# A change to a kernel

A Trainium2 kernel in raw Bass. Each change is traced through the code before it is run; then its result is given, and at the end why.

## The inputs

From the reference program:

~~~python
kernel_name = 'mk_decoder_postln_d4_seqx_r8_6c4b97'
~~~

The reference program's inputs, by name, type and shape:

~~~text
x: float32 [128, 64, 128]
ctx_1024: float32 [128, 64, 128]
itok_Bx1xSx1_0_63: int32 [128, 1, 64, 1]
mask_BxS2_ik0: int32 [128, 64]
L0_attn_wq: float32 [128, 128]
L0_attn_wk: float32 [128, 128]
L0_attn_wv: float32 [128, 128]
L0_attn_wo: float32 [128, 128]
L0_xattn_q_norm_w: float32 [8]
L0_xattn_k_norm_w: float32 [8]
L0_xattn_proj_w: float32 [128, 128]
L0_xattn_proj_b: float32 [128]
L0_ffn_router_weight: float32 [128, 8]
L0_ffn_w1: float32 [8, 128, 352]
L0_ffn_w2: float32 [8, 176, 128]
L1_attn_Wq: float32 [1024, 128]
L1_attn_Wk: float32 [256, 128]
L1_attn_Wv: float32 [256, 128]
L1_attn_Wo: float32 [128, 1024]
L1_xattn_Wq: float32 [128, 128]
L1_xattn_bq: float32 [128]
L1_xattn_Wk: float32 [128, 128]
L1_xattn_bk: float32 [128]
L1_xattn_Wv: float32 [128, 128]
L1_xattn_bv: float32 [128]
L1_xattn_Wo: float32 [128, 128]
L1_xattn_bo: float32 [128]
L1_ffn_in_proj_w: float32 [384, 128]
L1_ffn_in_proj_b: float32 [384]
L1_ffn_out_proj_w: float32 [128, 128]
L1_ffn_out_proj_b: float32 [128]
L1_ffn_ln1_g: float32 [128]
L1_ffn_ln1_b: float32 [128]
L1_ffn_ln2_g: float32 [128]
L1_ffn_ln2_b: float32 [128]
L1_ffn_w_group: float32 [128, 4]
L1_ffn_b_group: float32 [4]
L1_ffn_w_expert: float32 [4, 128, 2]
L1_ffn_b_expert: float32 [4, 2]
L1_ffn_w1: float32 [8, 128, 256]
L1_ffn_b1: float32 [8, 256]
L1_ffn_w2: float32 [8, 256, 128]
L1_ffn_b2: float32 [8, 128]
L2_attn_Wq: float32 [128, 128]
L2_attn_bq: float32 [128]
L2_attn_Wk: float32 [128, 128]
L2_attn_bk: float32 [128]
L2_attn_Wv: float32 [128, 128]
L2_attn_bv: float32 [128]
L2_attn_Wo: float32 [128, 128]
L2_attn_bo: float32 [128]
L2_xattn_Wq: float32 [128, 128]
L2_xattn_bq: float32 [128]
L2_xattn_Wk: float32 [128, 128]
L2_xattn_bk: float32 [128]
L2_xattn_Wv: float32 [128, 128]
L2_xattn_bv: float32 [128]
L2_xattn_Wo: float32 [128, 128]
L2_xattn_bo: float32 [128]
L2_ffn_ln_scale: float32 [128]
L2_ffn_ln_bias: float32 [128]
L2_ffn_attn_w: float32 [128, 128]
L2_ffn_attn_b: float32 [128]
L2_ffn_gate_w: float32 [8, 128]
L2_ffn_w1: float32 [8, 128, 512]
L2_ffn_b1: float32 [8, 512]
L2_ffn_w2: float32 [8, 512, 128]
L2_ffn_b2: float32 [8, 128]
L2_ffn_next_w: float32 [128, 128]
L2_ffn_next_b: float32 [128]
L3_attn_norm1_w: float32 [128]
L3_attn_Wx: float32 [128, 128]
L3_attn_Wy: float32 [128, 128]
L3_attn_conv_w: float32 [4, 128]
L3_attn_conv_b: float32 [128]
L3_attn_Wi: float32 [128, 128]
L3_attn_Wa: float32 [128, 128]
L3_attn_lam: float32 [128]
L3_attn_Wo: float32 [128, 128]
L3_attn_norm2_w: float32 [128]
L3_attn_Wg: float32 [128, 512]
L3_attn_Wu: float32 [128, 512]
L3_attn_Wd: float32 [512, 128]
L3_xattn_ln_q_w: float32 [128]
L3_xattn_ln_q_b: float32 [128]
L3_xattn_w_q: float32 [128, 128]
L3_xattn_b_q: float32 [128]
L3_xattn_ln_k_w: float32 [128]
L3_xattn_ln_k_b: float32 [128]
L3_xattn_w_k: float32 [128, 128]
L3_xattn_b_k: float32 [128]
L3_xattn_ln_v_w: float32 [128]
L3_xattn_ln_v_b: float32 [128]
L3_xattn_w_v: float32 [128, 128]
L3_xattn_b_v: float32 [128]
L3_xattn_ln_o_w: float32 [128]
L3_xattn_ln_o_b: float32 [128]
L3_xattn_w_o: float32 [128, 128]
L3_xattn_b_o: float32 [128]
L3_ffn_W_r: float32 [128, 128]
L3_ffn_W_k: float32 [128, 128]
L3_ffn_W_v: float32 [128, 128]
L3_ffn_mu_r: float32 [128]
L3_ffn_mu_k: float32 [128]
~~~

## The kernel

This version passes the check below. Parts that the changes do not touch are left out, as marked.

~~~python
from contextlib import ExitStack
import numpy as np
import concourse.bass as bass
from concourse import mybir
NB, SEQ, D = 128, 64, 128
HEADS, HD = 16, 8
P = 128
TOK = NB * SEQ
TILES = TOK // P
PAIRS = TILES // 2
BATCH = 512
NBATCH = TOK // BATCH
KVH, GD = 4, 64
HP, HQ = HEADS // 2, HEADS // 4
# ... lines 15 to 32 left out
class Signal:
    def __init__(self, ctx, nc, name):
        self.sem, self.base = ctx.enter_context(nc.semaphore(name)), 0
# ... lines 36 to 38 left out
        self.ctx, self.nc = ctx, nc
# ... lines 40 to 42 left out
    def advance(self, given, when=True):
        for name, n in given.items():
            if when:
                self[name].base += n
def after(count):
    return not isinstance(count, int) or count > 0
def pace(eng, S):
    eng.sem_inc(S["paced"].sem, 1)
class Memory(ExitStack):
# ... lines 52 to 54 left out
    def sb(self, name, shape, dt=F32):
        return self.enter_context(self.nc.sbuf_tensor(f"{self.layer}_{name}", shape, dt))
    def pb(self, name, shape, dt=F32):
        return self.enter_context(self.nc.psum_tensor(f"{self.layer}_{name}", shape, dt))
# ... lines 59 to 61 left out
        self.ok = i is not None or 0 <= c < n
        self.t = c if i is None else i * 4 + c
        self.par = c % 2
# ... lines 65 to 90 left out
def build(nc, io, out):
    ctx = ExitStack()
    with ctx:
        S = Signals(ctx, nc)
        def sb(name, shape, dt=F32):
            return ctx.enter_context(nc.sbuf_tensor(name, shape, dt))
        def pb(name, shape, dt=F32):
            return ctx.enter_context(nc.psum_tensor(name, shape, dt))
        X = sb("X", [P, TILES, D])
# ... lines 100 to 118 left out
        KB = sb("KB", [P, 2, HQ, 4, SEQ])
# ... lines 120 to 155 left out
        S.advance(dict(zeroed=1))
        def attention(L, q, k, v, o, qs=None, ks=None, gq=None, gqs=None, gk=None, gks=None, bq=None, bqs=None, bk=None, bks=None, bo=None,
# ... lines 158 to 160 left out
            CS = mem.sb("CS", [P, 2, 2, D])
            XR = mem.sb("XR", [P, 2, 2, D])
# ... lines 163 to 169 left out
            QK = mem.sb("QK", [P, 2, 2, 2 * P])
            KT, QT = QK[:, :, 0, :], QK[:, :, 1, :]
            VS = mem.sb("VS", [P, 2, 4, D]) if tables is not None else None
            PR = mem.sb("PR", [P, 2, HEADS, SEQ])
            PT = mem.sb("PT", [P, 2, HP, P])
            mx = mem.sb("mx", [P, 2, HEADS])
            rden = mem.sb("rden", [P, 2, HP, 2])
            ON = mem.sb("ON", [P, 2, D])
            OT = mem.sb("OT", [P, 2, P])
            RB = mem.sb("RB", [P, 2, 2, D])
# ... lines 180 to 185 stand in the diff
            OL = mem.sb("OL", [P, 2, D])
            SQ, Q4, Q2, Q1, MS = (mem.sb(n, [P, 2, HEADS * 2 * w]) for n, w in (("SQ", 8), ("Q4", 4), ("Q2", 2), ("Q1", 1), ("MS", 1))) if tally else [None] * 5
            MC = mem.sb("MC", [P, 2, HEADS * 2]) if tally else None
            psS = mem.pb("psS", [P, 4, 2 * HQ, SEQ])
            psP = mem.pb("psP", [P, 2, 4, P])
            psF = mem.pb("psF", [P, 512])
            psB = mem.pb("psB", [P, 512])
            psO, psOT, psJ = psB[:, 0:HP * VW], psP[:, 0, 0, :], psP[:, 1, 0, :]
            psSH = psS[:, :, 0:HQ, :]
            scale = HD ** -0.5
            MORE = (TILES - FIRST_X) // MORE_X
            e = 1 if ln_o else 0
            late = 1 if ks is None and not keymask else 0
            by_rows = tables is not None
            turn_c = cross and norm is not None and not by_rows
            raw = cross and norm != "ln" and not by_rows
            zero = zeros[:, 0:1]
            heads4 = lambda ap: ap.rearrange("p (r b) k -> p r b k", r=4)
            def made(eng, name, n):
                if after(n):
                    eng.wait_ge(S[name].sem, S[name].base + n)
            src = (CR if norm is None else CT) if cross else XT
            srcv = (CR if raw else CT) if cross else XT
            bias_row = rowx[:, 0, :] if ln_o else bo
            def parity_wait(eng, name, K, each):
                if K.i is None and K.c < 0:
                    return
                n = K.c // 4 if K.i is None else K.i + K.c // 4
                eng.wait_ge(S[f"{name}{K.u}"].sem, S[f"{name}{K.u}"].base + (n + 1) * each)
            def parity_sem(name, K):
                return S[f"{name}{K.u}"].sem
            def xrow(t):
                return X[:, t, :] if isinstance(t, int) else X[:, bass.ds(t, 1), :].rearrange("p a d -> p (a d)")
# ... lines 219 to 221 left out
            drain = 6 + e + late + (1 if affine is not None else 0) + (3 if tally else 0)
            with nc.Block() as block:
                @block.sync
                def _(sp):
                    def slot(T):
                        more = (T.c + 5) // 2
                        if arrive and T.i is None and T.par == 1 and 0 <= more < MORE:
                            tiles = slice(FIRST_X + more * MORE_X, FIRST_X + (more + 1) * MORE_X)
                            sp.dma_start(X[:, tiles, :], x_rows[:, tiles, :]).then_inc(S["rows_rest"].sem, 16)
# ... lines 231 to 248 stand in the diff
                            sp.dma_start(MI[:, N.u, :], io["mask"][bass.ds(N.p * 256, 256)].partition_broadcast(P)).then_inc(parity_sem("mask_in", N), 16)
                        if by_rows and N.ok:
                            made(sp, "o_v", N.p - 1)
                            for a in range(2):
                                pace(sp, S)
                                sp.dma_start(VS[64 * a:64 * a + 64, N.u, :, :], io["ctx"][bass.ds(N.p * 256, 256), :].rearrange("(s k) d -> k s d", s=4)).then_inc(parity_sem("ctx_in", N), 16)
                        if raw and N.ok:
                            made(sp, "f_v", N.p - 1)
                            pace(sp, S)
                            sp.dma_start(CR[:, N.u, :], io["ctxT"][:, bass.ds(N.p * 256, 256)]).then_inc(parity_sem("ctx_in", N), 16)
                    long_pipeline(sp, slot, drain, 12 if tally else 8)
                    if arrive:
                        sp.dma_start(W[:, FIRST_W:, :], io["W"][:, FIRST_W:, :]).then_inc(S["weights_rest"].sem, 16)
                        sp.dma_start(row[:, :, :], io["row"].partition_broadcast(P)).then_inc(S["weights_rest"].sem, 16)
                        sp.dma_start(angles[:, :, :], io["angles"]).then_inc(S["weights_rest"].sem, 16)
                        sp.wait_ge(S["weights_rest"].sem, S["weights_rest"].base + 48)
                @block.gpsimd
                def _(g):
                    def normalise(N, dst, src_, st, between, done):
# ... lines 268 to 270 left out
                        else:
                            nc.gpsimd.tensor_tensor(dst, src_, st[:, bass.ds(N.t, 2), 0:1].to_broadcast([P, 2, D]), ALU.subtract).then_inc(between.sem, 1)
                            g.wait_ge(between.sem, between.base + N.p + 1)
                            nc.gpsimd.tensor_tensor(dst, dst, st[:, bass.ds(N.t, 2), 1:2].to_broadcast([P, 2, D]), ALU.mult).then_inc(done.sem, 1)
                    def rope_rows(N):
                        pair = lambda ap: ap.rearrange("p (t d) -> p t d", t=2)
                        table = lambda n: tables[:, n, :].unsqueeze(1).to_broadcast([P, 2, D])
                        both = (CS[:, N.u], X[:, bass.ds(N.t, 2), :])
                        parity_wait(g, "rows_in", N, 16)
                        made(g, "ctx_normed", N.p)
                        made(g, "xs", N.p)
                        pace(g, S)
                        for n, rows in ((1, both[1]), (0, both[0])):
                            nc.gpsimd.tensor_tensor(pair(RA[:, n, 0]), rows, table(2 - 2 * n), ALU.mult).then_inc(S["rope_parts"].sem, 1)
                            for k in range(2):
                                m = nc.gpsimd.tensor_tensor(pair(RA[:, n, 1])[:, :, k:D:2], rows[:, :, 1 - k:D:2], table(3 - 2 * n)[:, :, k:D:2], ALU.mult)
                            m.then_inc(S["rope_parts"].sem, 1)
                        for n in (1, 0):
                            made(g, "rope_parts", 4 * N.p + 4 - 2 * n)
                            nc.gpsimd.tensor_tensor(RA[:, n, 0], RA[:, n, 0], RA[:, n, 1], ALU.add).then_inc(S["rope_sums"].sem, 1)
                        made(g, "f_k", N.p - 1)
                        for n, dst, st, done in ((1, XS, stat, "xs"), (0, CN, stat2, "ctx_normed")):
                            made(g, "rope_sums", 2 * N.p + 2 - n)
                            pace(g, S)
# ... lines 295 to 300 stand in the diff
                        nc.gpsimd.tensor_tensor(SQ[:, n, :].rearrange("p (t d) -> p t d", t=2), src_, src_, ALU.mult).then_inc(S[tally_].sem, 1)
                        for k, (a, b) in enumerate(((SQ, Q4), (Q4, Q2), (Q2, Q1))):
                            made(g, tally_, 4 * p + k + 1)
                            pair = a[:, n, :].rearrange("p (g h w) -> p g h w", g=2 * HEADS, h=2)
                            nc.gpsimd.tensor_tensor(b[:, n, :].rearrange("p (g w) -> p g w", g=2 * HEADS), pair[:, :, 0, :], pair[:, :, 1, :], ALU.add).then_inc(S[tally_].sem, 1)
                        made(g, tally_, 4 * p + 4)
                        made(g, read, p - 1)
                        pace(g, S)
                        nc.gpsimd.tensor_scalar(dst, Q1[:, n, :], 1.0 / HD, RMS_EPS, ALU.mult, ALU.add).then_inc(S[done].sem, 1)
                    def slot(T):
# ... lines 311 to 317 left out
                        F = T - 6 - e - late
                        U = F - 1
                        if U.par == 1 and U.ok and affine is not None:
                            rows = X[:, bass.ds(U.p * 2, 2), :]
                            made(g, "out_rows", U.p + 1)
                            pace(g, S)
                            nc.gpsimd.tensor_tensor(rows, rows, affine[0].unsqueeze(1).to_broadcast([P, 2, D]), ALU.mult).then_inc(S["scaled"].sem, 1)
                            made(g, "scaled", U.p + 1)
                            pace(g, S)
                            nc.gpsimd.tensor_tensor(rows, rows, affine[1].unsqueeze(1).to_broadcast([P, 2, D]), ALU.add)
                        if F.par == 1 and F.ok:
                            made(g, "stats", F.t + 1)
                            made(g, "out_rows", F.p - 1)
                            nc.gpsimd.tensor_tensor(rs[:, F.u, 0, :], mv[:, F.u, :, 1], eps[:, 0:2], ALU.add).then_inc(S["var_eps"].sem, 1)
                            made(g, "var_eps", F.p + 1)
                            nc.gpsimd.tensor_tensor(rs[:, F.u, 1, :], rs[:, F.u, 0, :], half[:, 0:2], ALU.pow).then_inc(S["rstd"].sem, 1)
                        N = T + 2
                        if T.par == 0 and N.ok and ks is not None:
                            made(g, "o_k", N.p + 1)
                            parity_wait(g, "keys_in", N - 4, 16 * HQ)
                            nc.gpsimd.tensor_tensor(KT[:, N.u], RA[:, 0, 0], RA[:, 0, 1], ALU.add).then_inc(S["k_roped"].sem, 1)
                        K = T + 1
                        if T.par == 1 and K.ok and qs is not None:
# ... lines 341 to 346 stand in the diff
                        if T.par == 0 and N.ok and by_rows:
                            rope_rows(N)
                        if T.par == 0 and N.ok and not by_rows:
                            if turn_c:
                                parity_wait(g, "rows_in", N, 16)
                                made(g, "f_tc", N.p - 1)
                                normalise(N, CN[:, N.u], CS[:, N.u], stat2, S["ctx_centred"], S["ctx_normed"])
                            made(g, "f_tx", N.p - 1)
                            xin = X[:, bass.ds(N.t, 2), :]
                            if norm == "ln":
                                nc.gpsimd.tensor_tensor(XS[:, N.u], xin, stat[:, bass.ds(N.t, 2), 1:2].to_broadcast([P, 2, D]), ALU.mult).then_inc(S["xs"].sem, 1)
                            elif norm:
                                normalise(N, XS[:, N.u], xin, stat, None, S["xs"])
                            else:
# ... lines 361 to 370 stand in the diff
                            mean_squares(Z.p, CS[:, Z.u], 0, MC[:, Z.u, :], "stat_root", "means")
                        if tally and T.par == 1 and Y.ok:
                            made(g, "out_rows", Y.p + 1)
                            mean_squares(Y.p, X[:, bass.ds(Y.p * 2, 2), :], 1, MS[:, Y.u, :], "stat2_root", "means2")
                    long_pipeline(g, slot, drain, 12 if tally else 8)
                @block.tensor
                def _(pe):
                    def fill_tx(M):
                        made(pe, "xs", M.p + 1)
                        made(pe, "o_tc" if turn_c else "o_q", M.p + 1 if turn_c else M.p)
# ... lines 381 to 383 left out
                    def fill_tc(M):
                        made(pe, "ctx_normed", M.p + 1)
# ... lines 386 to 389 left out
                    def fill_rows(N):
# ... lines 391 to 396 left out
                        m.then_inc(S["f_k"].sem, 1)
# ... lines 398 to 412 left out
                    def scores(T):
                        made(pe, "q_roped" if qs is not None else "o_k" if by_rows else "o_q", T.p + 1)
                        parity_wait(pe, "keys_in", T, 16 * HQ)
# ... lines 416 to 434 left out
                        m.then_inc(S["scores"].sem, 1)
# ... lines 436 to 446 left out
                    def slot(T):
# ... lines 448 to 457 left out
                        K = T + 1
# ... lines 459 to 503 left out
                    long_pipeline(pe, slot, drain, 12 if tally else 8)
                @block.scalar
                def _(act):
# ... lines 507 to 510 left out
                    def slot(T):
# ... lines 512 to 517 left out
                        if T.par == 0 and N.ok and by_rows:
                            made(act, "f_k", N.p + 1)
                            made(act, "scores", 2 * N.p - 2)
                            parity_wait(act, "keys_in", N - 4, 16 * HQ)
                            nc.scalar.activation(QK[:, N.u].rearrange("p c t -> p (c t)"), psF[:, :], ACT.Copy).then_inc(S["o_k"].sem, 1)
                        if T.par == 0 and N.ok and ks is None and not keymask and not by_rows:
                            made(act, "f_k", N.p + 1)
                            parity_wait(act, "keys_in", N - 4, 16 * HQ)
                            nc.scalar.activation(KT[:, N.u, :], psF[:, 0:256], ACT.Identity, bias=bk if bk is not None else zero).then_inc(S["o_k"].sem, 1)
                        K = T + 1
                        if T.par == 1 and K.ok and qs is None and not by_rows:
                            made(act, "f_q", K.p + 1)
                            made(act, "scores", 2 * K.p - 2)
                            nc.scalar.activation(QT[:, K.u, :], psF[:, 0:256], ACT.Identity, bias=bq if bq is not None else zero).then_inc(S["o_q"].sem, 1)
# ... lines 532 to 537 left out
                        if T.par == 0 and T.ok:
# ... lines 539 to 543 left out
                            for a in range(2):
                                if by_rows:
# ... lines 546 to 549 left out
                            m.then_inc(S["o_v"].sem, 1)
                        M = T + 3
                        if T.par == 1 and M.ok and not by_rows:
                            if turn_c:
                                made(act, "f_tc", M.p + 1)
                                made(act, "f_k" if raw else "f_v", M.p - 1)
                                nc.scalar.activation(CT[:, M.u, :], psF[:, 0:256], ACT.Copy).then_inc(S["o_tc"].sem, 1)
                            else:
                                rows_of_x(M)
                        if T.ok:
                            made(act, "shifted", T.t + 1)
# ... lines 561 to 566 stand in the diff
                    def rope_parts(N, filled, done, parts, tab, n, roped):
                        made(dv, filled, N.p + 1)
                        made(dv, roped, N.p)
                        by_seq = lambda ap: ap.rearrange("p (s k) -> p s k", s=4)
                        for j, (vec, op) in enumerate(parts):
                            table = rope[:, tab + j, :].unsqueeze(1).to_broadcast([P, 4, SEQ])
                            m = nc.vector.scalar_tensor_tensor(by_seq(RA[:, n, j]), by_seq(psF[:, 256 * j:256 * j + 256]), vec, table, op, ALU.mult)
                        m.then_inc(S[done].sem, 1)
                    def part(g_, b_):
                        return (g_, ALU.mult) if g_ is not None else (b_ if b_ is not None else zero, ALU.add)
                    def maximum(T):
                        if T.ok:
                            made(dv, "scores", T.t + 1)
                            nc.vector.tensor_reduce(heads4(mx[:, T.par, :].unsqueeze(2))[:, :, :, 0], psSH, AX, ALU.max).then_inc(S["maxed"].sem, 1)
                    def inputs(T):
                        N, K = T + 2, T + 1
                        if T.par == 0 and N.ok:
                            if ks is not None:
                                rope_parts(N, "f_k", "o_k", (part(gk, bk), part(gks, bks)), ck, 0, "k_roped")
                            elif keymask:
                                made(dv, "f_k", N.p + 1)
                                made(dv, "mask_used", N.p + 1)
                                parity_wait(dv, "keys_in", N - 4, 16 * HQ)
                                nc.vector.scalar_tensor_tensor(KT[:, N.u, :], psF[:, 0:256], bk, MF[:, N.u, :], ALU.add, ALU.mult).then_inc(S["o_k"].sem, 1)
                        if T.par == 1 and K.ok and qs is not None:
                            rope_parts(K, "f_q", "o_q", (part(gq, bq), part(gqs, bqs)), cq, 1, "q_roped")
                    def shift(T):
                        if T.ok:
                            made(dv, "maxed", T.t + 1)
                            made(dv, "turned_b", T.t - 1)
                            nc.vector.tensor_tensor(heads4(PR[:, T.par]), psSH, heads4(mx[:, T.par, :].unsqueeze(2)).to_broadcast([P, 4, HQ, SEQ]), ALU.subtract).then_inc(S["shifted"].sem, 1)
                    def small(T):
# ... lines 599 to 603 left out
                        if H.ok:
                            made(dv, "bn", H.t + 1)
                            pace(nc.vector, S)
                            nc.vector.bn_aggr(mv[:, H.u, H.par, :], st6[:, H.par, :]).then_inc(S["stats"].sem, 1)
                        if A.ok:
                            made(dv, "recip", A.t + 1)
                            made(dv, "o_ready" if ln_o else "o_turned", A.t - 1)
                            nc.vector.tensor_tensor(ON[:, A.par, :].rearrange("p (b h d) -> p b h d", h=2, d=HD),
                                                    o3[:, :, 0:2 * HD].rearrange("p b (h d) -> p b h d", h=2),
                                                    rden[:, A.par].unsqueeze(3).to_broadcast([P, HP, 2, HD]), ALU.mult).then_inc(S["normed"].sem, 1)
                        if J.ok:
# ... lines 615 to 618 left out
                            res = XR[:, J.u, J.par, :] if bias_row is not None else xrow(J.t)
                            nc.vector.tensor_tensor(RB[:, J.u, J.par, :], psJ, res, ALU.add).then_inc(S["res"].sem, 1)
# ... lines 621 to 623 left out
                        if J.ok:
                            made(dv, "res", J.t + 1)
                            made(dv, "stats", J.t - 1)
                            nc.vector.bn_stats(st6[:, J.par, :], RB[:, J.u, J.par, :]).then_inc(S["bn"].sem, 1)
# ... lines 628 to 631 left out
                        if ln_o and B.ok:
                            made(dv, "o_rstd", B.t + 1)
                            made(dv, "o_turned", B.t - 1)
                            nc.vector.tensor_scalar(OL[:, B.par, :], ON[:, B.par, :], mvo[:, B.par, 0:1], rso[:, B.par, 1:2], ALU.subtract, ALU.mult).then_inc(S["o_ready"].sem, 1)
                        if ln_o and A.ok:
                            made(dv, "o_bn", A.t + 1)
                            pace(nc.vector, S)
                            nc.vector.bn_aggr(mvo[:, A.par, :], st6o[:, A.par, :]).then_inc(S["o_stats"].sem, 1)
                    def slot(T):
                        if late:
                            small(T)
                            maximum(T)
                        else:
                            maximum(T)
                            inputs(T)
                        shift(T)
                        if not late:
                            small(T)
# ... lines 650 to 659 stand in the diff
                                pace(dv, S)
                                nc.vector.reciprocal(st[:, bass.ds(V_.p * 2, 2), :].rearrange("p t h -> p (t h)"), mean[:, V_.u, :]).then_inc(S[rooted].sem, 1)
                        M = T + 3
                        if T.par == 1 and M.ok and keymask:
# ... lines 664 to 670 stand in the diff
                                     "recip", "ot", "o_turned", "proj", "res", "bn", "stats"), TILES))
            S.advance(dict(keys_in0=8 * HQ * PAIRS, keys_in1=8 * HQ * PAIRS))
            S.advance(dict.fromkeys(("q_roped",), PAIRS), qs is not None)
            S.advance(dict.fromkeys(("k_roped",), PAIRS), ks is not None)
            S.advance(dict.fromkeys(("xres",), PAIRS), bias_row is not None)
            S.advance(dict(mask_used=PAIRS, mask_in0=8 * PAIRS, mask_in1=8 * PAIRS), keymask)
            S.advance(dict(ctx_in0=8 * PAIRS, ctx_in1=8 * PAIRS), raw)
            S.advance(dict(rows_in0=8 * PAIRS, rows_in1=8 * PAIRS, ctx_normed=PAIRS, f_tc=PAIRS, o_tc=PAIRS), turn_c)
            S.advance(dict(scaled=PAIRS), affine is not None)
            S.advance(dict(rows_rest=16 * MORE, weights_rest=48), arrive)
            S.advance(dict(ctx_centred=PAIRS), norm == "ln" and cross)
            S.advance(dict(rows_in0=8 * PAIRS, rows_in1=8 * PAIRS, squares=4 * PAIRS, squares2=4 * PAIRS, means=PAIRS, means2=PAIRS, stat_root=PAIRS, stat2_root=PAIRS), tally)
            S.advance(dict.fromkeys(("o_sum", "o_bn", "o_stats", "o_eps", "o_rstd", "o_ready"), TILES), ln_o)
            mem.close()
        def store():
            with nc.Block() as block:
                @block.sync
                def _(sp):
                    sp.dma_start(out.rearrange("(t p) d -> p t d", p=P), X[:, :, :]).then_inc(S["stored"].sem, 16)
# ... lines 690 to 721 left out
        def routed_experts(L, top, weights, router, bias=None, XO=None, later=None):
# ... lines 723 to 775 left out
            nb = mem.sb("nb", [P, 2, TB])
# ... lines 777 to 789 left out
            def made(eng, name, n):
                if n > 0:
                    eng.wait_ge(S[name].sem, S[name].base + n)
# ... lines 793 to 799 left out
            with nc.Block() as block:
                @block.sync
                def _(sp):
                    n = 3 if gated else 4
                    sp.dma_start(RW[:, :], io[router]).then_inc(S["router_in"].sem, 16)
                    sp.dma_start(TAB[:, :], io[f"rtab{top}"].partition_broadcast(P)).then_inc(S["router_in"].sem, 16)
                    sp.dma_start(TRI32[:, :], io["tri"]).then_inc(S["router_in"].sem, 16)
                    if not gated:
                        sp.dma_start(RBI[:, :], io[bias].partition_broadcast(P)).then_inc(S["router_in"].sem, 16)
# ... lines 809 to 825 left out
                    def expert(J):
# ... lines 827 to 829 left out
                        sp.dma_start(WB[:, J % 4, :], io[weights][bass.ds(which, P), :]).then_inc(S[WEIGHTS_IN[J % 4]].sem, 16)
                    def side_rows(b):
# ... lines 832 to 836 left out
                        sp.dma_start(CH[:, b % 2, :, :], io["ctx"][b * BATCH:(b + 1) * BATCH, :].rearrange("(t p) d -> p t d", p=P)).then_inc(S[name].sem, 16)
# ... lines 838 to 853 left out
                def _(g):
                    for p in parts:
                        for t in range(part_tile[p], part_tile[p + 1]):
                            if t % GT == 0:
                                made(g, "scanned", t // GT + 1)
                            for k in range(top):
                                nc.gpsimd.indirect_dma_start(out=sorted_x[p][:, :], out_offset=bass.IndirectOffsetOnAxis(ap=IDX[:, k, t:t + 1], axis=0),
                                                             in_=X[:, t, :], in_offset=None).then_inc(S[f"scattered{p}"].sem, 16)
                            if (t + 1) % TB == 0:
                                made(g, f"scattered{p}", 16 * top * (t + 1 - part_tile[p]))
                    def root(b):
                        made(g, "stats", b + 1)
                        made(g, "out_rows", b - 1)
                        nc.gpsimd.tensor_tensor(rt[:, 0, b % 2, 0, :], ag[:, 0, b % 2, :, 1], eps[:, 0:TB], ALU.add).then_inc(S["var_eps"].sem, 1)
                        made(g, "var_eps", b + 1)
                        nc.gpsimd.tensor_tensor(rt[:, 0, b % 2, 1, :], rt[:, 0, b % 2, 0, :], half[:, 0:TB], ALU.pow).then_inc(S["rstd"].sem, 1)
                    for p in parts:
# ... lines 871 to 876 left out
                        for b in range(lo, hi):
                            made(g, "mix", b - 3)
                            for t in range(b * TB, (b + 1) * TB):
                                for k in range(top):
                                    nc.gpsimd.indirect_dma_start(out=YG[:, b % 4, k, t % TB, :], out_offset=None, in_=sorted_y[p][:, :],
                                                                 in_offset=bass.IndirectOffsetOnAxis(ap=IDY[:, k, t:t + 1], axis=0)).then_inc(S[GATHERED[b % 4]].sem, 16)
# ... lines 883 to 959 left out
                def _(act):
# ... lines 961 to 981 left out
                    def root(n, b):
                        made(act, ("stats", "in_stats")[n], b + 1)
                        made(act, ("xn", "normed")[n], b - 1)
                        nc.scalar.activation(rt[:, n, b % 2, 0, :], ag[:, n, b % 2, :, 1], ACT.Sqrt, bias=eps[:, 0:1]).then_inc(S[("in_rstd", "rstd")[n]].sem, 1)
                    def tail(b):
                        C_ = b - (1 if gated else 2)
                        if C_ >= 0:
# ... lines 989 to 992 left out
                            m.then_inc(S["out_rows"].sem, 1)
# ... lines 994 to 999 left out
                    for J in range(BLOCKS):
                        if J + 1 < BLOCKS:
                            rows(J + 1)
                        for c in range(2):
# ... lines 1004 to 1008 left out
                            else:
                                made(act, "expert", J - 1)
                                nc.scalar.activation(G[:, J % 2, c, :], psH[:, c, :], ACT.Relu, bias=WB[:, J % 4, 512 + c:513 + c]).then_inc(S["g_ready"].sem, 1)
# ... lines 1012 to 1020 left out
                def _(dv):
# ... lines 1022 to 1029 left out
                    def choose_pair(g_):
# ... lines 1031 to 1034 left out
                        nc.vector.tensor_tensor(ex, lg, over(MG[:, 0, :], 8), ALU.subtract).then_inc(S["maxed"].sem, 1)
# ... lines 1036 to 1182 left out
                    def tail_pair(b):
                        A, B_ = b, b - 1
                        if 0 <= B_ < HERE:
                            made(dv, "rstd", B_ + 1)
                            made(dv, "out_rows", B_ - 1)
                            nc.vector.scalar_tensor_tensor(nb[:, B_ % 2, :], ag[:, 0, B_ % 2, :, 0], -1.0, rt[:, 0, B_ % 2, 1, :], ALU.mult, ALU.mult).then_inc(S["normed"].sem, 1)
# ... lines 1189 to 1199 left out
                    def tail_one(b):
# ... lines 1201 to 1214 left out
                        if C_ >= 0:
                            made(dv, "h_rstd", C_ + 1)
                            nc.vector.scalar_tensor_tensor(nb[:, C_ % 2, :], ag[:, 1, C_ % 2, :, 0], -1.0, rt[:, 1, C_ % 2, 1, :], ALU.mult, ALU.mult).then_inc(S["normed"].sem, 1)
# ... lines 1218 to 1273 left out
        class LateRows:
# ... lines 1275 to 1289 left out
            def made(self, eng, name, n):
                if n > 0:
                    eng.wait_ge(S[name].sem, S[name].base + n)
            def fetch(self, g, T):
# ... lines 1294 to 1301 left out
                for k in range(2):
                    nc.gpsimd.indirect_dma_start(out=self.YG[:, j % 4, k, :], out_offset=None, in_=self.sorted_y[t >= self.edge][:, :],
                                                 in_offset=bass.IndirectOffsetOnAxis(ap=self.IDY[:, k, t:t + 1], axis=0)).then_inc(S[f"gathered{j % 4}"].sem, 16)
# ... lines 1305 to 1313 left out
            def mix(self, dv, T):
                j, a, b = self.tile(T, 0), self.tile(T, 1), self.tile(T, 3)
                if j is not None:
# ... lines 1317 to 1319 left out
                    nc.vector.scalar_tensor_tensor(self.ACC[:, j % 4, :], self.YG[:, j % 4, 0, :], self.gate[:, 0, t:t + 1], X[:, t, :], ALU.mult, ALU.add).then_inc(S["own"].sem, 1)
# ... lines 1321 to 1327 left out
                if b is not None:
                    self.made(dv, "in_rstd", b + 1)
                    self.made(dv, "late_rows", b - 3)
                    nc.vector.scalar_tensor_tensor(self.nb[:, b % 4:b % 4 + 1], self.ag[:, b % 4, 0:1], -1.0, self.rt[:, b % 4, 1:2], ALU.mult, ALU.mult).then_inc(S["late_shift"].sem, 1)
# ... lines 1332 to 1334 left out
            def rows(self, act, T):
# ... lines 1336 to 1339 left out
                nc.scalar.activation(X[:, TILES - LATER + j, :], self.ACC[:, j % 4, :], ACT.Identity, scale=self.rt[:, j % 4, 1:2], bias=self.nb[:, j % 4:j % 4 + 1]).then_inc(S["late_rows"].sem, 1)
# ... lines 1341 to 1352 left out
        def row_root(B, ag, rt):
            nc.gpsimd.wait_ge(S["stats"].sem, S["stats"].base + B.b + 1)
            nc.gpsimd.tensor_tensor(rt[:, B.u, 0, :], ag[:, B.u, :, 1], eps[:, 0:TB], ALU.add).then_inc(S["var_eps"].sem, 1)
            nc.gpsimd.wait_ge(S["var_eps"].sem, S["var_eps"].base + B.b + 1)
            nc.gpsimd.tensor_tensor(rt[:, B.u, 1, :], rt[:, B.u, 0, :], half[:, 0:TB], ALU.pow).then_inc(S["rstd"].sem, 1)
        def row_out(B, src, ag, rt):
            nc.vector.wait_ge(S["rstd"].sem, S["rstd"].base + B.b + 1)
# ... lines 1360 to 1362 left out
            m.then_inc(S["out_rows"].sem, 1)
# ... lines 1364 to 1392 left out
        def expert_blocks():
# ... lines 1394 to 1401 left out
            RB = mem.sb("RB", [P, 2, TB, D])
# ... lines 1403 to 1408 left out
            def made(eng, name, n):
                if after(n):
                    eng.wait_ge(S[name].sem, S[name].base + n)
            def mask_in(B):
                return S["side_in1"] if B.u else S["side_in0"]
            with nc.Block() as block:
                @block.sync
                def _(sp):
                    def slot(B):
                        if B.c == -1 and B.i is None:
                            sp.dma_start(B2[:, :], io["b2c"]).then_inc(S["weights_in"].sem, 16)
                            sp.dma_start(cellq[:, :], io["cellT"]).then_inc(S["weights_in"].sem, 16)
                        if B.ok:
                            made(sp, "expert", B.b - 1)
                            got = (S["w_in0"] if B.u == 0 else S["w_in1"]).sem
                            sp.dma_start(B1[:, B.u, :], io["b1c"][bass.ds(B.e * P, P), :]).then_inc(got, 16)
                            sp.dma_start(W1[:, B.u, :], io["w1c"][bass.ds(B.e * D, D), :]).then_inc(got, 16)
                            sp.dma_start(W2[:, B.u, :, :], io["w2c"][bass.ds(B.e * FC * D, FC * D), :].rearrange("(c p) d -> p c d", p=P)).then_inc(got, 16)
# ... lines 1427 to 1433 left out
                def _(g):
                    def slot(B):
                        N, E = B + 1, B - 2
                        if N.ok:
                            made(g, "turned", N.b - 1)
                            nc.gpsimd.tensor_copy(XS[:, N.u], X[:, N.rows, :]).then_inc(S["xs"].sem, 1)
# ... lines 1440 to 1490 left out
                def _(act):
                    def slot(B):
                        A = B - 1
                        if B.ok:
                            made(act, "turned", B.b + 1)
                            made(act, "attn", B.b - 1)
                            nc.scalar.activation(XNT[:, B.u, :], psN[:, :], ACT.Identity, scale=C("L2g"), bias=C("L2b")).then_inc(S["xnt_out"].sem, 1)
                        if A.ok:
                            made(act, "next", A.b + 1)
                            made(act, "back", A.b - 1)
                            nc.scalar.activation(F[:, A.u, :], psF[:, :], ACT.Gelu, bias=C("L2fnb")).then_inc(S["next_out"].sem, 1)
                        if B.ok:
                            made(act, "expert", B.b - 1)
                            for c in range(FC):
                                made(act, "hidden", FC * B.b + c + 1)
                                nc.scalar.activation(H[:, B.u, c, :], psH[:, c % 2, :], ACT.Gelu, bias=B1[:, B.u, c:c + 1]).then_inc(S["gelu"].sem, 1)
                    deep_micros(act, slot)
                @block.vector
                def _(dv):
                    def slot(B):
# ... lines 1511 to 1525 left out
                        if A.ok:
# ... lines 1527 to 1530 left out
                            nc.vector.tensor_scalar(EO[:, A.u, :], psE[:, :], B2[:, bass.ds(A.e, 1)], None, ALU.add).then_inc(S["expert_out"].sem, 1)
# ... lines 1532 to 1536 left out
                        if E.ok:
                            made(dv, "back", E.b + 1)
                            made(dv, "out_rows", E.b - 1)
                            nc.vector.tensor_tensor(RB[:, E.u], psB[:, :].rearrange("p (t d) -> p t d", d=D), X[:, E.rows, :], ALU.add).then_inc(S["res"].sem, 1)
# ... lines 1541 to 1552 left out
                        if A.ok:
                            dv.wait_ge(mask_in(A).sem, mask_in(A).base + 32 * (A.e + 1))
                            made(dv, "side_made", A.b)
                            nc.vector.tensor_tensor(KEEP[:, :, :], MK[:, A.u, :, :], cellq[:, A.rows].unsqueeze(2).to_broadcast([P, TB, SEQ]), ALU.not_equal).then_inc(S["mask_keep"].sem, 1)
                            made(dv, "mask_keep", A.b + 1)
                            nc.vector.scalar_tensor_tensor(maskk[:, A.rows, :], KEEP[:, :, :], NEG, causal[:, :].unsqueeze(1).to_broadcast([P, TB, SEQ]), ALU.mult, ALU.add).then_inc(S["side_made"].sem, 1)
# ... lines 1559 to 1563 left out
        def channel_mix():
# ... lines 1565 to 1571 left out
            RG, RB = mem.sb("RG", [P, 2, TB, D]), mem.sb("RB", [P, 2, TB, D])
# ... lines 1573 to 1576 left out
            def made(eng, name, n):
                if after(n):
                    eng.wait_ge(S[name].sem, S[name].base + n)
# ... lines 1580 to 1597 left out
                            nc.gpsimd.tensor_copy(XS[:, M.u], X[:, M.rows, :]).then_inc(S["xs"].sem, 1)
# ... lines 1599 to 1603 left out
                            nc.gpsimd.tensor_tensor(RB[:, A.u], RB[:, A.u], X[:, A.rows, :], ALU.add).then_inc(S["res"].sem, 1)
# ... lines 1605 to 1671 left out
        def recurrent_block():
# ... lines 1673 to 1684 left out
            YB, XC, RG, IG = (mem.sb(n, [P, 2, BATCH]) for n in ("YB", "XC", "RG", "IG"))
# ... lines 1686 to 1691 left out
            RB = mem.sb("RB", [P, 2, TB, D])
# ... lines 1693 to 1699 left out
            def made(eng, name, n):
                if after(n):
                    eng.wait_ge(S[name].sem, S[name].base + n)
# ... lines 1703 to 1922 left out
                            nc.vector.tensor_tensor(RB[:, E.u], rows4(psK[:, :]), H1[:, E.u], ALU.add).then_inc(S["res"].sem, 1)
# ... lines 1924 to 1985 left out
        def grouped_attention(later):
# ... lines 1987 to 1991 left out
            QT = mem.sb("QT", [P, 2, QC, 2 * P])
            KT = mem.sb("KT", [P, 2, 2, 2 * P])
# ... lines 1994 to 1997 left out
            RB, st, ag, rs = mem.sb("RB", [P, 2, D]), mem.sb("st", [P, 2, 6]), mem.sb("ag", [P, 2, 2]), mem.sb("rs", [P, 2, 2])
# ... lines 1999 to 2002 left out
            scale = GD ** -0.5
# ... lines 2004 to 2027 left out
                        eng.wait_ge(S["scores"].sem, S["scores"].base + 2 * N.p - 2)
# ... lines 2029 to 2031 left out
                        eng.wait_ge(S["scores"].sem, S["scores"].base + 2 * N.p - 2)
# ... lines 2033 to 2056 left out
                            nc.gpsimd.tensor_copy(XS[:, N.u], X[:, bass.ds(N.t, 2), :]).then_inc(S["xs"].sem, 1)
# ... lines 2058 to 2060 left out
                                g.wait_ge(S["out_rows"].sem, S["out_rows"].base + A.t - 1)
                            nc.gpsimd.tensor_tensor(rs[:, A.par, 0:1], ag[:, A.par, 1:2], eps[:, 0:1], ALU.add).then_inc(S["var_eps"].sem, 1)
                            g.wait_ge(S["var_eps"].sem, S["var_eps"].base + A.t + 1)
                            nc.gpsimd.tensor_tensor(rs[:, A.par, 1:2], rs[:, A.par, 0:1], half[:, 0:1], ALU.pow).then_inc(S["rstd"].sem, 1)
# ... lines 2065 to 2074 left out
                            pe.wait_ge(S["xs"].sem, S["xs"].base + N.p + 1)
# ... lines 2076 to 2112 left out
                            m.then_inc(S["scores"].sem, 1)
# ... lines 2114 to 2128 left out
                                pe.wait_ge(S["res"].sem, S["res"].base + A.t)
# ... lines 2130 to 2178 left out
                            dv.wait_ge(S["scores"].sem, S["scores"].base + T.t + 1)
# ... lines 2180 to 2203 left out
                            dv.wait_ge(S["rstd"].sem, S["rstd"].base + E.t + 1)
                            nc.vector.tensor_scalar(X[:, bass.ds(E.t, 1), :].rearrange("p a d -> p (a d)"), RB[:, E.par, :],
                                                    ag[:, E.par, 0:1], rs[:, E.par, 1:2], ALU.subtract, ALU.mult).then_inc(S["out_rows"].sem, 1)
# ... lines 2207 to 2209 left out
                                dv.wait_ge(S["out_rows"].sem, S["out_rows"].base + A.t - 1)
                            nc.vector.tensor_tensor(RB[:, A.par, :], psJ, X[:, bass.ds(A.t, 1), :].rearrange("p a d -> p (a d)"), ALU.add).then_inc(S["res"].sem, 1)
                            dv.wait_ge(S["res"].sem, S["res"].base + A.t + 1)
# ... lines 2213 to 2278 left out
def kernel(**inputs):
# ... lines 2280 to 2282 left out
    T = lambda n: a[n].T
# ... lines 2284 to 2352 left out
    io = {n: nc.dram_tensor("in_" + n, v.shape, mybir.dt.from_np(v.dtype), kind="ExternalInput").ap() for n, v in arrays.items()}
    out = nc.dram_tensor("out", (TOK, D), F32, kind="ExternalOutput").ap()
    build(nc, io, out)
    res = run_bass_kernel_spmd(nc, [{"in_" + n: v for n, v in arrays.items()}], core_ids=[0])
    return res.results[0]["out"].reshape(NB, SEQ, D)
~~~

## The check

Each version is built for the chip and then run in the instruction-level simulator with its race detector on. The run must end, and the outputs must be finite and agree with the reference within bounds. A version can fail by a data race, a semaphore race, a deadlock, NaN or inf, wrong values, a read of memory that it has not written, or a refusal by the build. The simulator fills memory that was never written with NaN and refuses most reads of bytes that still belong to an earlier tile.

## Change 1, to the kernel above

~~~diff
--- before.py
+++ after.py
@@ -180,6 +180,7 @@
             st6 = mem.sb("st6", [P, 2, 6])
             mv = mem.sb("mv", [P, 2, 2, 2])
             rs = mem.sb("rs", [P, 2, 2, 2])
+            nb = mem.sb("nb", [P, 2, 2])
             st6o = mem.sb("st6o", [P, 2, 6])
             mvo = mem.sb("mvo", [P, 2, 2])
             rso = mem.sb("rso", [P, 2, 2])
@@ -231,18 +232,18 @@
                         if T.par == 1:
                             return
                         K, N, R_ = T + 2, T + 4, T + 6
+                        if (turn_c or tally or by_rows) and R_.ok:
+                            if by_rows:
+                                made(sp, "rope_parts", 4 * R_.p - 4)
+                            else:
+                                made(sp, "means" if tally else "ctx_normed", R_.p - 1)
+                            pace(sp, S)
+                            sp.dma_start(CS[:, R_.u, :, :], io["ctx"][bass.ds(R_.p * 256, 256), :].rearrange("(t p) d -> p t d", p=P)).then_inc(parity_sem("rows_in", R_), 16)
                         if K.ok:
                             made(sp, "k_roped" if ks is not None else "o_k", K.p + 1)
                             made(sp, "scores", 2 * K.p - 2)
                             for b in range(HQ):
                                 sp.dma_start(KB[b:P:HQ, K.u, b, :, :].rearrange("p s k -> p (s k)"), KT[b:P:HQ, K.u, :]).then_inc(parity_sem("keys_in", K), 16)
-                        if (turn_c or tally or by_rows) and R_.ok:
-                            if by_rows:
-                                made(sp, "rope_parts", 4 * R_.p - 6)
-                            else:
-                                made(sp, "means" if tally else "ctx_normed", R_.p - 1)
-                            pace(sp, S)
-                            sp.dma_start(CS[:, R_.u, :, :], io["ctx"][bass.ds(R_.p * 256, 256), :].rearrange("(t p) d -> p t d", p=P)).then_inc(parity_sem("rows_in", R_), 16)
                         if keymask and N.ok:
                             made(sp, "mask_used", N.p - 1)
                             pace(sp, S)
@@ -295,6 +296,11 @@
                             r = st[:, bass.ds(N.t, 2), :].rearrange("p t (r b) -> p (t r) b", b=HQ).unsqueeze(3).to_broadcast([P, 8, HQ, HD])
                             nc.gpsimd.tensor_tensor(dst[:, N.u].rearrange("p t (r d b) -> p (t r) b d", r=4, b=HQ),
                                                     RA[:, n, 0].rearrange("p (g b d) -> p g b d", g=8, d=HD), r, ALU.mult).then_inc(S[done].sem, 1)
+                    def residual(T):
+                        A = T - 3 - late
+                        if A.par == 0 and A.ok and bias_row is not None:
+                            made(g, "res", 2 * (A.p - 1))
+                            nc.gpsimd.tensor_tensor(XR[:, A.u], X[:, bass.ds(A.t, 2), :], bias_row.unsqueeze(1).to_broadcast([P, 2, D]), ALU.add).then_inc(S["xres"].sem, 1)
                     def mean_squares(p, src_, n, dst, read, done):
                         tally_ = ("squares", "squares2")[n]
                         pace(g, S)
@@ -341,6 +347,8 @@
                             made(g, "o_q", K.p + 1)
                             made(g, "scores", 2 * K.p - 2)
                             nc.gpsimd.tensor_tensor(QT[:, K.u], RA[:, 1, 0], RA[:, 1, 1], ALU.add).then_inc(S["q_roped"].sem, 1)
+                        if by_rows:
+                            residual(T)
                         N = T + 4
                         if arrive and T.i is None and T.c == 7:
                             g.wait_ge(S["rows_rest"].sem, S["rows_rest"].base + 16 * MORE)
@@ -361,10 +369,8 @@
                                 nc.gpsimd.tensor_copy(XS[:, N.u], xin).then_inc(S["xs"].sem, 1)
                             if keep is not None:
                                 nc.gpsimd.tensor_tensor(keep[0][:, bass.ds(N.t, 2), :], xin, keep[1].unsqueeze(1).to_broadcast([P, 2, D]), ALU.add)
-                        A = T - 3 - late
-                        if A.par == 0 and A.ok and bias_row is not None:
-                            made(g, "res", 2 * (A.p - 1))
-                            nc.gpsimd.tensor_tensor(XR[:, A.u], X[:, bass.ds(A.t, 2), :], bias_row.unsqueeze(1).to_broadcast([P, 2, D]), ALU.add).then_inc(S["xres"].sem, 1)
+                        if not by_rows:
+                            residual(T)
                         Z, Y = T + 4, T - 9
                         if tally and T.par == 0 and Z.ok:
                             parity_wait(g, "rows_in", Z, 16)
@@ -561,6 +567,12 @@
                             nc.scalar.activation(PR[:, T.par], PR[:, T.par], ACT.Exp, scale=scale).then_inc(S["probs"].sem, 1)
                         if T.par == 1 and M.ok and turn_c:
                             rows_of_x(M)
+                        A = T - 6 - e - late
+                        if A.par == 1 and A.ok:
+                            made(act, "mean_out", A.p + 1)
+                            for a in range(2):
+                                m = nc.scalar.activation(xrow((A - 1 + a).t), RB[:, A.u, a, :], ACT.Identity, scale=rs[:, A.u, 1, a:a + 1], bias=nb[:, A.u, a:a + 1])
+                            m.then_inc(S["out_rows"].sem, 1)
                     long_pipeline(act, slot, drain, 12 if tally else 8)
                 @block.vector
                 def _(dv):
@@ -650,10 +662,8 @@
                         A = T - 6 - e - late
                         if A.par == 1 and A.ok:
                             made(dv, "rstd", A.p + 1)
-                            for a in range(2):
-                                xo = xrow((A - 1 + a).t)
-                                m = nc.vector.tensor_scalar(xo, RB[:, A.u, a, :], mv[:, A.u, a, 0:1], rs[:, A.u, 1, a:a + 1], ALU.subtract, ALU.mult)
-                            m.then_inc(S["out_rows"].sem, 1)
+                            made(dv, "out_rows", A.p - 1)
+                            nc.vector.scalar_tensor_tensor(nb[:, A.u, :], mv[:, A.u, :, 0], -1.0, rs[:, A.u, 1, :], ALU.mult, ALU.mult).then_inc(S["mean_out"].sem, 1)
                         for V_, par, mean, st, tallied, rooted in ((T + 3, 1, MC, stat2, "means", "stat_root"), (T - 10, 0, MS, stat, "means2", "stat2_root")):
                             if tally and T.par == par and V_.ok:
                                 made(dv, tallied, V_.p + 1)
@@ -664,7 +674,7 @@
                             parity_wait(dv, "mask_in", M, 16)
                             nc.vector.tensor_scalar(MF[:, M.u, :], MI[:, M.u, :], 0.0, None, ALU.not_equal).then_inc(S["mask_used"].sem, 1)
                     long_pipeline(dv, slot, drain, 12 if tally else 8)
-            S.advance(dict.fromkeys(("xs", "rstd", "var_eps", "out_rows", "f_k", "o_k", "o_v"), PAIRS))
+            S.advance(dict.fromkeys(("mean_out", "xs", "rstd", "var_eps", "out_rows", "f_k", "o_k", "o_v"), PAIRS))
             S.advance(dict.fromkeys(("f_tx", "f_q", "f_v", "o_tx", "o_q"), PAIRS), not by_rows)
             S.advance(dict(rope_parts=4 * PAIRS, rope_sums=2 * PAIRS, ctx_normed=PAIRS, rows_in0=8 * PAIRS, rows_in1=8 * PAIRS, ctx_in0=16 * PAIRS, ctx_in1=16 * PAIRS), by_rows)
             S.advance(dict.fromkeys(("scores", "shifted", "maxed", "probs", "pt_a", "pt_b", "turned_a", "turned_b", "pv", "normed",
~~~

### Trace

1. Hunks, in order.
 - `nb` is a new SBUF tensor [P, 2, 2], 16 bytes of fp32 per partition.
 - sync: the `CS` load moves ahead of the `KB` loads. Its by_rows wait goes from `4 * R_.p - 6` to `4 * R_.p - 4`.
 - gpsimd: the `XR` add becomes `residual(T)`, called before the row work when by_rows and at its old place otherwise.
 - scalar: a new tail block writes two rows of `X` from `RB`, `rs` and `nb`, waits `mean_out` and increments `out_rows`.
 - vector: the two `tensor_scalar` row writes go. One `scalar_tensor_tensor` writes `nb`, waits `rstd` and `out_rows`, and increments `mean_out`.
 - `mean_out` joins the names advanced by PAIRS.

2. `CS` reuse when by_rows. Is 4p-4 enough now that the `KB` wait no longer stands in front? `rope_rows` runs `(1, both[1]), (0, both[0])`, so pair q gives 4q+1 and 4q+2 for x and 4q+3 and 4q+4 for `CS`. Slot p%2 last held pair p-2, whose last read is 4(p-2)+4 = 4p-4. The old 4p-6 covered only the x half. It was completed by the `o_k` wait in front: K = T+2 and R_ = T+6, so K.p = R_.p-2, and `o_k` of that pair lies behind its `ctx_normed`. The change of constant matches the move. For p = 0 and 1 the counts are -4 and 0, and `after` drops them; p = 2 waits 4, p = 20 waits 76, and p = 63 waits 248. The k=0 multiply has no increment. It is followed on the same queue by the k=1 multiply, each of whose cores takes its own partitions in turn, so the marked completion covers it.

3. Can the earlier `CS` wait block the keys for ever? sync at slot T needs pair (T+2)/2 multiplied, which gpsimd does at slot T-2 (N = T'+4). That needs `rows_in` for the pair, issued at sync slot T-4. The score and key waits reachable from there concern keys issued by sync at slot T-4 or before. With turn_c or tally the wait is `ctx_normed` or `means` R_.p-1, again gpsimd slot T-2 work. No cycle. `rows_in0/1` stay unambiguous: the load of pair p starts after gpsimd consumed p-2, which had waited for that parity's full 16.

4. `residual` early. With late = 1, A = T-4 and even T applies. It waits `res` 2(A.p-1), that is, every tile of pair A.p-2, the last being T-7. At T = 20, A.p = 8 and the wait is 14, tile 13. Tile 13 comes from vector work some slots back, which needs none of the rope work of pair 12 that now follows. `XR[:, A.u]` last held pair A.p-2, so the overwrite is guarded by the same wait. `X` at pair 8 is still unmodified, because the final write comes at A = T-6-e-late. Closed by `made(g, "res", 2 * (A.p - 1))`.

5. Arithmetic. Old: (RB - mean) * rstd. New: `nb` = mean * -1 * rstd, and the activation computes rstd * RB + nb. The Trainium skill (ScalarE page) gives func(scale * in + bias) with per-partition pointers, so the values agree to rounding. `mv[:, A.u, :, 0]` and `rs[:, A.u, 1, :]` are both [P, 2], as is `nb[:, A.u, :]`; the column slices are [P, 1]. Everything is in SBUF, fp32, from partition 0, so the instructions are legal. Each `nb` column read was written by the pair's own vector instruction.

6. Ordering of the scalar reads. `mean_out` A.p+1 follows the vector wait on `rstd`, which follows gpsimd's `stats`, which follows `bn` and `res`. So `RB`, `rs` and `nb` are all complete. Earlier readers of the `X` rows (residual on gpsimd, or vector's `res` add) lie in the same chain: gpsimd did its own before `var_eps`, and vector's `res` comes before the `stats` that gpsimd waits for.

7. Reuse of the small tensors. `rs` for pair p+2 is written after `made(g, "out_rows", F.p - 1)`, which now reports the scalar reads; the vector read of `rs` precedes them. `nb` for p is rewritten after `made(dv, "out_rows", A.p - 1)`, so pair p-2 is out. `mv` is read by vector and gpsimd as before: the scalar block does not touch it.

8. Reuse of `RB`. This is the access that changed engine: vector writes `RB[:, J.u, J.par, :]` while scalar may still read pair J.p-2. Is there a wait? The new `out_rows` wait in the A block is too old: before J reaches pair p, the last A block was for pair p-2, or at most p-1, giving pairs up to p-4 or p-3. gpsimd's `F.p - 1` wait has the same lag. What is needed is `out_rows` J.p-1 in the J block, and lines 615 to 618, which hold its waits, are left out. The printed J code does wait even against vector's own reads (`made(dv, "stats", J.t - 1)` before `st6`), and both printed analogues, `made(dv, "out_rows", E.b - 1)` and the `A.t - 1` wait, stand before an `RB` write. This is not proof; it stays the open item.

9. If that wait is present, does it deadlock? Vector's pair p-2 tail falls at slot 2p+3+e+late. The old code had to read `RB` of p-2 before writing pair p, so J's slot for tile 2p is a later one. Scalar's tail is last in its slot and needs only the vector tail of that same slot, which needs gpsimd's F block and `small` of the same slot. Scalar's earlier work in the slot (`o_k`, `o_v`, `probs`) is already issued. Vector then waits in the next slot for something scalar can finish. No cycle.

10. Other consumers of `out_rows`. The affine block waits U.p+1, for U = F-1, the scalar tail of the slot before. `Y = T - 9` at odd T needs tile T-8, the scalar tail at slot T-2+e+late, no later than T, after gpsimd's own F block. Both now see scalar's completion. The increment sits on the second activation, and the ScalarE queue is strict FIFO per the Trainium skill (PSUM page), so the first row is covered.

11. `mean_out`: one increment per pair, PAIRS in all, and the base advances by PAIRS in every attention call. `out_rows` still gets one per pair, from one engine. How `Signals` makes a name is left out (lines 36 to 42). The new tensor `nb` is 16 bytes per partition.

12. Weighing. Every printed hazard closes, and the two subtle edits (4p-4 with the move, the `nb` reuse wait) are exact. The riskiest new access is scalar's read of `RB` against vector's later `res` write. Its closing line would be an `out_rows` wait in lines 615 to 618, which the printed analogues make likely; were it absent, a data race would come first. The forecast is a pass.

Verdict before the run: it passes the check (chance of passing: 80 in 100).

### Result

The version passed the check. It also gave the right result on a Trainium2 chip.

## Why change 1 passed

A near version failed with a data race:

~~~text
RaceCondition: Single-core race (core 0)
WRITE(L0x_CS) without proper synchronization with prior op READ(L0x_CS) which is Pool instruction #490, but this WRITE is only synchronized with Pool instructions through #489. The current op is SDMA packets on HWDGE queue of SP (qSPDynamicHW) engines 0,1,2,3,4,5,6,7,8,9,10,11,12,13,14,15 (#178 on engine 0).
Prior Instruction I-4161 :  PL TensorTensor out=[dt.float32@L0x_RA_set:[[1024, 128], [1, 256]]] in=[dt.float32@L0x_CS_set:[[512, 128], [1, 256]], dt.float32@turn_rows_set+256:[[512, 128], [0, 2], [1, 128]]] op=AluOpType.mult  update:S[rope_parts]++1
[cut]
~~~

From that version to this one:

~~~diff
--- before.py
+++ after.py
@@ -235,5 +235,5 @@
                         if (turn_c or tally or by_rows) and R_.ok:
                             if by_rows:
-                                made(sp, "rope_parts", 4 * R_.p - 6)
+                                made(sp, "rope_parts", 4 * R_.p - 4)
                             else:
                                 made(sp, "means" if tally else "ctx_normed", R_.p - 1)
~~~

The delicate place is the `CS` load. The change moves it ahead of the key loads, so the wait `made(sp, "k_roped" if ks is not None else "o_k", K.p + 1)` no longer stands in front of it. That wait had protected the old constant: K is T+2 and R_ is T+6, so K.p equals R_.p - 2, and `o_k` of that pair comes after its `ctx_normed`.

Now only the `rope_parts` wait guards the slot. `rope_rows` runs `((1, both[1]), (0, both[0]))`, so pair q counts 4q+1 and 4q+2 for the `X` half, then 4q+3 and 4q+4 for `CS`. Slot `R_.u` last held pair R_.p - 2, whose last `CS` read brings the count to 4 * R_.p - 4. This version waits for exactly that.

The near version waited for 4 * R_.p - 6, the end of the `X` half. Its message names the next Pool multiply, #490, which reads `L0x_CS` into `RA` and increments `rope_parts`, while the DMA write was ordered only through #489. That is the first multiply of the `CS` half, count 4q+3. The counting comes from the code; the message confirms it.

The moved row write is ordered by `mean_out`, and reuse of `nb` by `made(dv, "out_rows", A.p - 1)`.

The trace in hindsight. Step 2 decided it: it derived 4p-4 as the last `CS` read and named the `o_k` wait that had covered 4p-6. The near version's message bears that out.

Step 2 has one false example, "p = 63 waits 248". TILES is 64 and PAIRS is 32, so the last pair is 31 and its wait is 120. The finding is unaffected.

Steps 8, 9 and 12 rested partly on left-out lines, the ones before the `RB` write in the `J.ok` block. The pass settles for the simulator that this reuse is ordered; which wait does it is not printed. Step 3's claim about the reachable key waits was only sketched; the pass shows no deadlock. Step 12 ranked `RB` as riskiest, whereas the near failure lay in `CS`.

To carry over. When a DMA load into a reused slot is moved ahead of another wait on its queue, check whether that wait was what covered the slot's last reads. Then count the increments of the remaining semaphore up to the last read of that buffer.
